# A change to a kernel

A Trainium2 kernel in raw Bass for eight cores. Each change is traced through the code before it is run; then its result is given, and at the end why.

## The inputs

From the reference program:

~~~python
kernel_name = 'mk_conv_attn_hybrid_d2_conv_nchw96_83e6d9'
~~~

The reference program's inputs, by name, type and shape, before any split over the cores:

~~~text
x: float32 [8, 96, 56, 56]
L0_conv_w_qkv: float32 [288, 96]
L0_conv_b_qkv: float32 [288]
L0_conv_w_dm: float32 [49, 64, 7, 7]
L0_conv_b_dm: float32 [49]
L0_conv_bias_table: float32 [49, 3]
L0_conv_w_proj: float32 [96, 96]
L0_conv_b_proj: float32 [96]
L1_attn_Wqkv: float32 [96, 288]
L1_attn_bqkv: float32 [288]
L1_attn_Wff: float32 [96, 96]
L1_attn_bff: float32 [96]
L1_ffn_W1: float32 [384, 96]
L1_ffn_b1: float32 [384]
L1_ffn_W2: float32 [96, 384]
L1_ffn_b2: float32 [96]
~~~

## The kernel

This version passes the check below. Parts that the changes do not touch are left out, as marked.

~~~python
import concourse.bass as bass
from concourse import mybir
from contextlib import ExitStack
F32, F32R, BF16 = mybir.dt.float32, mybir.dt.float32r, mybir.dt.bfloat16
F16, F8 = mybir.dt.float16, mybir.dt.float8e5
ALU = mybir.AluOpType
ACT = mybir.ActivationFunctionType
AX = mybir.AxisListType
CORES = 8
C, H, W = 96, 56, 56
N = H * W
NH, HD, WIN = 3, 32, 7
NO = WIN * WIN
PAD = WIN // 2
HP, WP = H + 2 * PAD, W + 2 * PAD
CA = C + 1
ROWS2 = H // 2
ROWP = HP // 2
NP = 7
TILES = 15
PN = ROWP * TILES
XN = HP * TILES
MN = ROWS2 * (W // 4)
YT = 4
ZERO, HALF, TWO, MTWO, ONE, MONE, INF = range(NP)
GROUPS = (2, 2, 2, 2, 2, 2, 1)
GSCALE = (-1.0 / 2, 32.0 / 45, 1.0 / 36, -1.0 / 60, -1.0 / 3, 1.0 / 9, 1.0)
XF_OPS = 12
# ... lines 29 to 35 stand in the diff
KDVE = (MTWO, MONE, INF)
KACT = (ZERO, HALF, TWO, ONE)
LAST_EV = 8
LAST_LG = 3
T = 4
TAPS_OF = {"P": (0, 4), "Q": (4, 3), "R": (7, 4)}
XT = 11
QK_ROWS = ((0, 9), (9, 8))
T = 4
QW = T + WIN - 1
NQ = QW * QW
NB1 = W // T
NB = NB1 * NB1
HB = NB // 2
UNITS = NH * 4
SEG, LEAD = 131, 30
NCH = 7
CP = N // NCH
CB = NB // NCH
SR = CP // W + 2 * PAD
VR = 6
# ... lines 57 to 59 left out
STRIPS = 5
PT = CP // 4
LH, LD = 6, 16
FF = 3
CHAIN = 4
NW = 16
AV = (("value_sum", 0, 0), ("windows", 0, 2), ("windows", 0, 3), ("project", 1), ("tok_split", 2),
      ("value_sum", 0, 1), ("tok_n", 2), ("residual", 1), ("windows", -1, 0), ("value_sum", 0, 2), ("tok_t", 1),
      ("value_sum", 0, 3), ("windows", -1, 1), ("gram", 2))
ONCE = {0: [("soft_max", UNITS - 2)], 1: [("soft_exp", UNITS - 2)], 2: [("probs", UNITS - 2)],
        3: [("soft_max", UNITS - 1)], 4: [("soft_exp", UNITS - 1), ("strip", 5)], 6: [("probs", UNITS - 1)],
        8: [("strip", 6)]}
SLOT = (("ln2_n", 1), ("attn", 0), ("hidden", 2, 0), ("ln2", 0), ("q_bf16", 1), ("hidden", 2, 1),
        ("hidden", 2, 2), ("ffn_out", 3), ("xq", 1), ("ffn_bias", 3))
# ... lines 74 to 131 stand in the diff
            if 0 <= t < NCH:
                if what == "windows":
                    out += [("windows", t * 7 + q) for q in range(*ZSUB[m[0]]) if t * 7 + q >= 6]
                elif what == "value_sum":
                    out += [("value_sum", t * ZG + m[0])] + ONCE.get(t * ZG + m[0], [])
                else:
                    out.append((what, t, *m))
    out.append(("gram_sum",))
    out += [("chain", c) for c in range(CHAIN)]
    for k in range(NCH + 3):
        for what, behind, *m in SLOT:
            if what == "attn":
                out += [("attn", t) for t in (range(2) if k == 0 else (k + 1,)) if t < NCH]
            elif 0 <= k - behind < NCH:
                out.append((what, k - behind, *m))
    return out
ORDER = order()
def build(nc, x_d, w_qkv, b_qkv, w_dm, b_dm, table, w_proj, b_proj, wqkv1, bqkv1, wff, bff,
          w1, b1, w2, b2, out_d):
    ctx = ExitStack()
    with ctx:
# ... lines 153 to 156 left out
        PS = [ctx.enter_context(nc.psum_tensor(f"bank{b}", [128, 512], F32)) for b in range(8)]
# ... lines 158 to 161 left out
        prep_ps = PS[7]
        win_ps, z_ps = (PS[2], PS[0], PS[1]), PS[6:8]
        proj_ps, tok1_ps, gram_ps = PS[5], PS[3], PS[4]
# ... lines 165 to 167 left out
        ident = sb("ident", [128, 128])
        identb = sb("identb", [128, 128], BF16)
# ... lines 170 to 172 left out
        lg = sb("lg", [2 * NO, T, MN])
        ev = sb("ev", [2 * NO, 7, MN])
        ex = sb("ex", [HB, 2, 8, NO])
        exw = sb("exw", [HB, 4, T * (SEG + 1)])
        ah = sb("ah", [128, NB, NH * T * T], F16)
        al = sb("al", [128, NB, NH * T * T], F16)
        gst = sb("gst", [C, NCH, 6]); gmv = sb("gmv", [C, 2]); gdv = sb("gdv", [C, 4])
        tst = sb("tst", [PT, 2, 4, 6]); tmv = sb("tmv", [PT, 2, 4, 2]); trs = sb("trs", [PT, 2, 4])
        mx = sb("mx", [HB, 2, 8]); sm = sb("sm", [HB, 2, 8]); rs = sb("rs", [HB, 2, 8])
        mhalf = sb("mhalf", [128, 4])
        wqk = sb("wqk", [CA, NH, 2 * HD])
        wv = sb("wv", [C, CA])
        wpt = sb("wpt", [C, C])
        ph = sb("ph", [CA, NH, C])
        bo = sb("bo", [2 * NO, NH]); bdm = sb("bdm", [2 * NO, 1])
# ... lines 188 to 198 left out
        with ExitStack() as conv_ctx:
# ... lines 200 to 202 left out
            pl = conv_ctx.enter_context(nc.sbuf_tensor("pl", [128, NP, PN], F32))
            qkh, qkl = (conv_ctx.enter_context(nc.sbuf_tensor(n, [128, NP, PN], F32R)) for n in ("qkh", "qkl"))
            wch, wcl = (conv_ctx.enter_context(nc.sbuf_tensor(n, [128, 2 * NP - 1, YT * 2 * NO], F32R))
                        for n in ("wch", "wcl"))
        vh = sb("vh", [NQ, VR, 4, 128], F16)
        vl = sb("vl", [NQ, VR, 4, 128], F16)
        strips = [sb(f"strip{t}", [CA, NB1 * SR * QW]) for t in range(STRIPS)]
        assert 2 * VR * 4 * 128 * 2 + 2 * NB1 * SR * QW * 4 <= (6 + 4 + 2 + NP) * PN * 4
        z_sb = sb("z_sb", [CA, 2, CB * NH * T * T])
# ... lines 212 to 234 left out
        s_b2q = ws[0:C, 1233:1234].bitcast(F8)[:, 0:1]
        s_w1b = ws[:, 1240:1384].bitcast(BF16).rearrange("p (m c) -> p m c", m=FF)
        s_w2b = ws[0:C, 1384:1576].bitcast(BF16)
        dm_n = KH * WIN
        s_ah = ah[:, :, :].rearrange("p b n -> p (b n)").bitcast(F32)
        s_raw = s_ah[0:NO, 0:dm_n * WIN]
        s_ring = s_ah[0:NO, 0:WSLOTS * KH * (WIN + 2)].rearrange("p (k n) -> p k n", k=WSLOTS)
        s_tap = al[:, :, :].rearrange("p b n -> p (b n)").bitcast(F32)[0:NO, 0:WIN * KH * (WIN + 2)]
        s_tap = s_tap.rearrange("p (k n) -> p k n", k=WIN)
        s_mix = lg[0:NO, :, :].rearrange("p x n -> p (x n)")[:, 0:3 * dm_n].rearrange("p (k n) -> p k n", k=3)
        names = """
         x_in0 x_in1 w_dm_in w_qk_in w_in const_ok dm_pad_ok wqk_pe wqk_ok wt_pe wch_ok wcl_ok tap_ok ring_ok comb_ok
# ... lines 247 to 253 stand in the diff
         attn_mm t1_ok t1_t q8_ok qb_ok xq_t xq_ok
         hid_mm h16_ok h16b_ok h16c_ok h8_ok y_mm y16_ok y16b_ok o_ok out_ok0 out_ok1"""
        S = {n: ctx.enter_context(nc.semaphore(n)) for n in names.split()}
        (x_in0, x_in1, w_dm_in, w_qk_in, w_in, const_ok, dm_pad_ok, wqk_pe, wqk_ok, wt_pe, wch_ok, wcl_ok, tap_ok, ring_ok, comb_ok,
# ... lines 258 to 264 stand in the diff
         attn_mm, t1_ok, t1_t, q8_ok, qb_ok, xq_t, xq_ok,
         hid_mm, h16_ok, h16b_ok, h16c_ok, h8_ok, y_mm, y16_ok, y16b_ok, o_ok, out_ok0, out_ok1) = \
            [S[n] for n in names.split()]
        out_ok, x_in = (out_ok0, out_ok1), (x_in0, x_in1)
        N_CONST_GN, N_CONST_QK, N_CONST, N_WIN, N_ALL = 3, 9, 15, 17, 20
        xp_v = xp[:, :].rearrange("p (r c) -> p r c", c=WP)
        x1_rows = x1[:, :].rearrange("p (r c) -> p r c", c=W)
        XN_ROWS = ((0, 32), (32, H))
        def product(h, k):
            return NP * h + k
        def raw_bank(n):
            return raw_ps[n] if n < len(raw_ps) else raw_ps[0]
        def conv_bank(gg):
            return conv_ps[gg % 3][0:2 * NO, 0:MN]
        def conv_released(e, gg):
            h, k = divmod(gg, NP)
# ... lines 281 to 286 left out
        def tap(x0, x1):
            return s_tap[:, x0:x1, KH:KH * (WIN + 1)]
        def mix(n0, n1):
            return s_mix[:, n0:n1, :]
        def turned(k, grp):
            if k in (ZERO, INF):
                return s_tap[:, 3 if k == INF else 4 * grp, :]
            return s_ring[:, (2 * (k - HALF) + grp) % WSLOTS, :]
        def combined(k, grp):
            n = (2 * (k - HALF) + grp) % WSLOTS
            return s_ring[:, n:n + 1, KH:KH * (WIN + 1)]
        def wt_bank(k, grp):
            return wt_ps[weight(k, grp) % 2][:, 0:YT * 2 * NO]
        def diagonal(slot, vy):
            flat = exw[:, slot * 2 + vy, 0:T * (SEG + 1)]
            return flat.rearrange("p (x s) -> p x s", s=SEG + 1)[:, :, LEAD:LEAD + WIN * QW]\
                .rearrange("p x (i j) -> p x i j", j=QW)[:, :, :, 0:WIN]
        def unit(g):
            return g // 2 % 2, g // 4, g % 2
        def lt_bank(g):
            return PS[6] if g % 2 and g < UNITS - 2 else PS[3]
        def lg_v(g, x):
            half, h, a = unit(g)
            return lg[:, x, (2 * a + half) * HB:(2 * a + half + 1) * HB]
        def probs_v(t, g, vy):
            half, h, a = unit(g)
            n0 = h * T * T + (2 * a + vy) * T
            return t[0:NQ, half * HB:(half + 1) * HB, n0:n0 + T]
        def probs_bank(g, vy):
            return lt_bank(g) if vy else pt_ps
        def probs_ps(g, vy):
            return probs_bank(g, vy)[0:NQ, 0:T * HB].rearrange("p (b x) -> p b x", x=T)
# ... lines 319 to 322 left out
        def run(stages):
            for what, *a in ORDER:
                if what in stages:
                    stages[what](*a)
        block = ctx.enter_context(nc.Block())
        @block.sync
        def _(e):
# ... lines 330 to 332 left out
            for dst, src in (
                    (s_qkv, w_qkv.rearrange("(m o) c -> o m c", m=3)),
                    (wqk[C:CA, :, 0:HD], b_qkv[0:C].rearrange("(a h o) -> a h o", a=1, h=NH)),
                    (wqk[C:CA, :, HD:2 * HD], b_qkv[C:2 * C].rearrange("(a h o) -> a h o", a=1, h=NH))):
                e.dma_start(dst, src, allow_slow_non_contiguous=True).then_inc(w_qk_in, 16)
            e.dma_start(s_raw, w_dm.rearrange("o c y x -> o (c y x)")).then_inc(w_dm_in, 16)
            for dst, src in (
                    (bo[0:NO, :], table), (bo[NO:2 * NO, :], table),
                    (bdm[0:NO, :], b_dm.rearrange("(o a) -> o a", a=1)),
                    (bdm[NO:2 * NO, :], b_dm.rearrange("(o a) -> o a", a=1)),
# ... lines 343 to 349 left out
                e.dma_start(dst, src, allow_slow_non_contiguous=True).then_inc(w_in, 16)
# ... lines 351 to 353 left out
            run({"ffn_out": ffn_out})
# ... lines 355 to 357 left out
        def _(e):
            made = [0]
            def const(ins):
                ins.then_inc(const_ok, 1)
                made[0] += 1
                e.wait_ge(const_ok, made[0])
# ... lines 364 to 372 left out
            const(e.memset(ident[:, :], 0.0))
            const(e.affine_select(out=ident[:, :], in_=ident[:, :], compare_op=ALU.not_equal, fill=1.0, base=0,
# ... lines 375 to 380 left out
            const(e.memset(bass.AP(pl, INF * PN + TILES - 1, [[NP * PN, 128], [TILES, ROWP]]), 0.0))
            assert made[0] == N_CONST_QK
            const(e.memset(exw[:, :, :], 0.0))
            const(e.tensor_copy(identb[:, :], ident[:, :]))
            const(e.memset(mask[:, :], float(LD) ** -0.5))
            blocks(mask, LD)
            const(e.memset(bfr[0:C, :], 0.0))
            assert made[0] == N_CONST
            e.wait_ge(gn_var2, 1)
            e.tensor_scalar(gdv[:, 3:4], gdv[:, 3:4], 1e-5, None, ALU.add).then_inc(geps_ok, 1)
            e.wait_ge(geps_ok, 1)
            e.tensor_tensor(gdv[:, 3:4], gdv[:, 3:4], mhalf[0:C, 0:1], ALU.pow).then_inc(gn_rs, 1)
            e.wait_ge(tap_ok, 3)
            e.memset(s_ring.rearrange("p k (y c) -> p k y c", c=KH)[:, :, 0:WIN + 2:WIN + 1, :], 0.0).then_inc(ring_ok, 1)
            def strip_part(t):
                if t == 0:
                    e.wait_ge(qk_lo, NP * NH)
                    const(e.memset(vh[:, :, :, CA:128], 0.0))
# ... lines 399 to 405 stand in the diff
                dst = strip_buf[t % STRIPS].rearrange("p (b y x) -> p b y x", y=SR, x=QW)
                e.tensor_copy(dst, src).then_inc(strip_ok, 1)
                if t == 2:
                    const(e.memset(tok[:, :, :, C:CA], 1.0))
                    const(e.memset(thl[:, 0, :, :, CA:128], 0.0))
                    const(e.memset(thl[:, 1, :, :, CA:128], 0.0))
                    assert made[0] == N_ALL
            def rstd(n):
                e.wait_ge(mv_ok, n + 1)
                e.tensor_scalar(trs[:, n % 2, :], tmv[:, n % 2, :, 1], 1e-5, None, ALU.add).then_inc(eps_ok, 1)
                e.wait_ge(eps_ok, n + 1)
                e.tensor_tensor(trs[:, n % 2, :], trs[:, n % 2, :], mhalf[0:PT, :], ALU.pow).then_inc(trs_ok, 1)
# ... lines 418 to 421 left out
            def ffn_out(t):
# ... lines 423 to 425 left out
                e.tensor_tensor(xo[:, t % 2, :], x1[:, t * CP:(t + 1) * CP], y16, ALU.add).then_inc(o_ok, 1)
            run({"strip": strip_part, "tok_t": rstd, "tok_split": tok_split,
                 "ln2": lambda t: rstd(NCH + t), "ffn_out": ffn_out})
        @block.tensor
        def _(e):
            e.wait_ge(const_ok, N_CONST_GN)
# ... lines 432 to 435 left out
            e.wait_ge(const_ok, N_CONST_QK)
            e.wait_ge(w_qk_in, 16 * 3)
            for m in range(2):
                e.transpose(PS[6 + m][0:C, 0:C], s_qkv[:, m, :], ident[0:C, 0:C]).then_inc(wqk_pe, 1)
            def weights(k):
                if k in (ZERO, INF):
                    e.wait_ge(tap_ok, 1 if k == ZERO else 2)
                    e.wait_ge(dm_pad_ok, 1)
                else:
                    e.wait_ge(comb_ok, COMB_READY[k])
                    e.wait_ge(ring_ok, 1)
                for grp in range(GROUPS[k]):
                    n = weight(k, grp)
                    if n >= 2:
                        e.wait_ge(wcl_ok, n - 1)
                    for yy in range(2 * YT):
# ... lines 452 to 457 stand in the diff
                    e.wait_ge(wqk_ok, 3)
                    e.wait_ge(gn_var2, 1)
                    e.wait_ge(xn_ok, 1 if n < 2 else 2)
                if g >= 3:
                    e.wait_ge(raw_ok, g if h else 1)
                r0, r1 = RAW[n]
                for f in range(2):
                    last = e.matmul(raw_bank(g)[64 * f:64 * f + 64, 0:(r1 - r0) * WP], wqk[:, h, :],
                                    xp_v[:, 2 * r0 + f:2 * r1:2, :], start=True, stop=True)
                last.then_inc(raw_mm, 1)
            def conv(h, k, part):
                gg = product(h, k)
                if part == 0:
                    if h == 0:
                        e.wait_ge(wcl_ok, weight(k, GROUPS[k] - 1) + 1)
# ... lines 473 to 475 left out
                for y in range(YT):
                    for term, (wt, src) in enumerate(((wch, qkh), (wch, qkl), (wcl, qkh))):
                        rhs = bass.AP(src, k * PN + y * TILES + part, [[NP * PN, 128], [TILES, 2], [2 * TILES, NB1], [1, NB1]])
                        last = e.matmul(conv_bank(gg), wt[:, weight(k, part), y * 2 * NO:(y + 1) * 2 * NO], rhs,
                                        start=(part == 0 and y == 0 and term == 0),
                                        stop=(part == GROUPS[k] - 1 and y == YT - 1 and term == 2))
                if part == GROUPS[k] - 1:
                    last.then_inc(conv_ok, 1)
            def prep(n):
                b = prep_ps
                if n == 0:
                    e.wait_ge(w_in, 16 * NW)
                    e.wait_ge(const_ok, N_CONST)
                else:
                    e.wait_ge(prep_ok, n)
                if n == 0:
                    ins = e.transpose(b[0:C, 0:C], s_proj, ident[0:C, 0:C])
                elif n == 1:
                    ins = e.transpose(b[0:C, 0:CA], wa[:, 0:C], ident[0:CA, 0:CA])
                elif n < 2 + FF:
                    e.wait_ge(quant_ok2, 1)
                    ins = e.transpose(b[0:C, 0:64].bitcast(BF16), s_w1b[:, n - 2, :], identb[:, :])
                elif n < 2 + 2 * FF:
                    m = n - 2 - FF
                    ins = e.transpose(b[:, 0:C // 2].bitcast(BF16), s_w2b[:, m * 128:(m + 1) * 128],
                                      identb[0:C, 0:C])
                else:
                    h = n - 2 - 2 * FF
                    ins = e.matmul(b[0:CA, 0:C], wv[h * HD:(h + 1) * HD, :], wpt[h * HD:(h + 1) * HD, :],
                                   start=True, stop=True)
                ins.then_inc(prep_pe, 1)
            def soft_max(g):
                e.wait_ge(lg_ok, LAST_LG * (g // 4 + 1))
                e.wait_ge(ev_free, len(KDVE) * (g // 4 + 1))
                if g == UNITS - 1:
                    e.wait_ge(al_ok, 2 * g)
                elif g >= 2:
                    e.wait_ge(al_ok, 2 * g - 2)
                for x in range(T):
                    last = e.transpose(lt_bank(g)[0:HB, x * 2 * NO:(x + 1) * 2 * NO], lg_v(g, x),
                                       ident[0:2 * NO, 0:2 * NO])
# ... lines 517 to 523 stand in the diff
                    o0 = LEAD - QW * (2 * (g % 2) + vy)
                    for px in range(T):
                        o = px * SEG + o0
                        last = e.transpose(probs_bank(g, vy)[0:NQ, px:T * (HB - 1) + px + 1:T],
                                           exw[:, g % 2 * 2 + vy, o:o + NQ], ident[0:HB, 0:HB])
                    last.then_inc(pt_ok, 1)
            def windows(q):
                t = q // 7
                if q % 7 == 0:
                    strip_wait(e, t)
                if q == 0:
                    e.wait_ge(raw_ok, 4 * NH)
                elif q == 1:
                    conv_released(e, NP * NH - 3)
                elif q == 2:
                    conv_released(e, NP * NH - 2)
                else:
                    e.wait_ge(vl_ok, q - 2)
                for b in range(4):
                    by, bx = (4 * q + b) // NB1 - 2 * t, (4 * q + b) % NB1
                    o = (bx * SR + T * by) * QW
                    last = e.transpose(win_ps[q % 3][0:NQ, b * CA:(b + 1) * CA],
                                       strip_buf[t % STRIPS][:, o:o + NQ], ident[0:CA, 0:CA])
                last.then_inc(win_ok, 1)
            def value_sum(zg):
# ... lines 549 to 551 left out
                e.wait_ge(al_ok, 2 * UNITS if 4 * q1 > HB else 2 * UNITS - 4)
                if zg >= 2:
                    e.wait_ge(z_ok, zg - 1)
                else:
                    e.wait_ge(prep_ok, 11)
                for q in range(q0, q1):
                    for b in range(4):
                        blk = 4 * q + b
                        o = (blk - 4 * q0) * NH * T * T
                        for n, (a, v) in enumerate(((ah, vh), (al, vh), (ah, vl))):
                            last = e.matmul(z_ps[zg % 2][:, o:o + NH * T * T], v[:, q % VR, b, :],
                                            a[0:NQ, blk, :], start=(n == 0), stop=(n == 2))
                last.then_inc(z_mm, 1)
            def project(t):
                e.wait_ge(z_ok, ZG * (t + 1))
                conv_released(e, NP * NH - 1)
                e.wait_ge(xt_t, max(t - 1, 0))
                zv = z_sb[:, t % 2, :].rearrange("p (b n) -> p b n", b=CB)
                for h in range(NH):
                    last = e.matmul(proj_ps[0:C, 0:CP], ph[:, h, :], zv[:, :, h * T * T:(h + 1) * T * T],
                                    start=(h == 0), stop=(h == NH - 1))
                last.then_inc(proj_ok, 1)
            def to_tokens(bank, t):
                for k in range(4):
                    last = e.transpose(bank[0:PT, k * C:(k + 1) * C],
                                       x1[:, t * CP + k * PT:t * CP + (k + 1) * PT], ident[0:C, 0:C])
                return last
            def tok_transpose(t):
                e.wait_ge(x1_ok, t + 1)
                e.wait_ge(tok_ok, t)
                e.wait_ge(al_ok, 2 * UNITS)
                to_tokens(tok1_ps, t).then_inc(tok_t, 1)
            def gram(t):
# ... lines 585 to 587 left out
                for k in range(4):
                    e.transpose(tok_t_ps[0:CA, k * PT:(k + 1) * PT], tok[:, t % 2, k, :], ident[0:PT, 0:PT])
                e.wait_ge(tl_ok, t + 1)
                for k in range(4):
                    for n, (a, b) in enumerate(((0, 0), (0, 1), (1, 0))):
                        last = e.matmul(gram_ps[:, 0:CA], thl[:, t % 2, k, a, :], thl[:, t % 2, k, b, 0:CA],
                                        start=(t == 0 and k == 0 and n == 0),
                                        stop=(t == NCH - 1 and k == 3 and n == 2))
                last.then_inc(gram_ok, 1)
            def chain(c):
# ... lines 598 to 614 left out
            def xq_part(t):
                e.wait_ge(qb_ok, t + 1)
                for k in range(4):
                    last = e.transpose(token_ps[t % 2][0:C, k * PT // 2:(k + 1) * PT // 2].bitcast(BF16),
                                       qb[:, k, :], identb[0:PT, 0:PT])
                last.then_inc(xq_t, 1)
            def hidden(t, part):
                if part == 0:
                    e.wait_ge(xq_ok, t + 1)
                    for m in range(FF):
                        if t:
                            e.wait_ge(h16_ok, FF * (t - 1) + m + 1)
                        e.matmul(hid_ps[m][:, 0:CP], w1t[:, m * 128:(m + 1) * 128], xq[t % 2], start=True, stop=True)\
                         .then_inc(hid_mm, 1)
            def ffn_out(t):
                e.wait_ge(h8_ok, FF * (t + 1))
                e.wait_ge(y16_ok, t)
                for m in range(FF):
# ... lines 633 to 640 stand in the diff
            def copy(out, in_):
                return e.activation(out, in_, ACT.Copy)
            def scaled(out, in_, by):
                return e.activation(out, in_, ACT.Copy, scale=by)
            def single():
                src = s_raw.rearrange("p (c y x) -> p x y c", y=WIN, x=WIN)
                dst = s_tap.rearrange("p x (y c) -> p x y c", c=KH)[:, :, 1:WIN + 1, :]
                e.wait_ge(w_dm_in, 16)
                copy(dst[:, 0:5:4], src[:, 0:5:4]).then_inc(tap_ok, 1)
                copy(dst[:, 1:4], src[:, 1:4]).then_inc(tap_ok, 1)
                copy(dst[:, 5:7], src[:, 5:7]).then_inc(tap_ok, 1)
            def weights_high(k):
                for grp in range(GROUPS[k]):
                    e.wait_ge(wt_pe, weight(k, grp) + 1)
                    scaled(wch[:, weight(k, grp), :], wt_bank(k, grp), GSCALE[k]).then_inc(wch_ok, 1)
            def raw(h, n):
# ... lines 657 to 661 left out
                src = bass.AP(raw_bank(g), 0, [[512, 128], [1, 6], [WP, r1 - r0], [T, TILES]])
                copy(dx[:, :, r0 * TILES:r1 * TILES].rearrange("p s (r n) -> p s r n", n=TILES), src)\
                    .then_inc(raw_ok, 1)
            def qk(h, k):
                gg = product(h, k)
                e.wait_ge(xf_ok, XF_OPS * h + XF_READY[k])
                if h:
                    e.wait_ge(conv_ok, gg - NP + 1)
                copy(qkh[:, k, :], pl[:, k, :]).then_inc(qk_hi, 1)
            def evac(h, k):
                if k in KACT:
                    e.wait_ge(conv_ok, product(h, k) + 1)
                    e.wait_ge(ev_ok, LAST_EV * h)
                    if k == ONE:
                        e.wait_ge(ev_free, len(KDVE) * h + 1)
                    slot = {ZERO: 0, HALF: 1, TWO: 2, ONE: 2}[k]
                    copy(ev[:, slot, :], conv_bank(product(h, k))).then_inc(ev_act, 1)
            def quantise():
                e.wait_ge(w_in, 16 * NW)
# ... lines 681 to 707 stand in the diff
                for vy in range(2):
                    e.wait_ge(pt_ok, 2 * g + vy + 1)
                    copy(probs_v(ah, g, vy), probs_ps(g, vy)).then_inc(ah_ok, 1)
            def windows(q):
                e.wait_ge(win_ok, q + 1)
                if q == 0:
                    e.wait_ge(const_ok, N_WIN)
                if q >= VR:
                    e.wait_ge(z_mm, group_of_quad(q - VR) + 1)
                copy(vh[:, q % VR, :, 0:CA], win_v(q)).then_inc(vh_ok, 1)
            def value_sum(zg):
                t, sub = divmod(zg, ZG)
                e.wait_ge(z_mm, zg + 1)
                if sub == 0 and t >= 2:
                    e.wait_ge(proj_ok, t - 1)
                n0, n1 = (4 * NH * T * T * b for b in ZSUB[sub])
                copy(z_sb[:, t % 2, n0:n1], z_ps[zg % 2][0:CA, 0:n1 - n0]).then_inc(z_ok, 1)
            def tok_split(t):
# ... lines 726 to 728 left out
                else:
                    e.wait_ge(const_ok, N_ALL)
                copy(thl[:, t % 2, :, 0, 0:CA], tok[:, t % 2, :, :]).then_inc(th_ok, 1)
            def gram(t):
# ... lines 733 to 741 left out
                    e.wait_ge(hid_mm, FF * (t - 1))
                copy(xq[t % 2], token_ps[t % 2][0:C, 0:CP // 2].bitcast(BF16)).then_inc(xq_ok, 1)
            def hidden(t, m):
                f = FF * t + m
                e.wait_ge(hid_mm, f + 1)
                e.wait_ge(h8_ok, max(f - 1, 0))
                h = h16[:, f % 2, :]
                copy(h, hid_ps[m][:, 0:CP]).then_inc(h16_ok, 1)
                if m < FF - 1:
                    e.wait_ge(h16_ok, f + 1)
                    e.activation(h, h, ACT.Relu, bias=b1q[:, m:m + 1]).then_inc(h16b_ok, 1)
            def ffn_out(t):
# ... lines 754 to 760 stand in the diff
        def _(e):
            e.memset(s_tap.rearrange("p k (y c) -> p k y c", c=KH)[:, :, 0:WIN + 2:WIN + 1, :], 0.0).then_inc(dm_pad_ok, 1)
            for k in range(NCH):
                if k in (0, NCH // 2):
                    e.wait_ge(x_in[k // 3], 16)
                last = e.bn_stats(gst[:, k, :], x1[:, k * CP:(k + 1) * CP])
            last.then_inc(gst_ok, 1)
            e.wait_ge(gst_ok, 1)
            e.bn_aggr(gmv[:, :], gst[:, :, :]).then_inc(gn_st, 1)
            e.wait_ge(gn_mm, 1)
            e.tensor_copy(gdv[:, 0:1], gn_ps[0:C, 0:1]).then_inc(gn_mean, 1)
            e.wait_ge(gn_mean, 1)
            e.tensor_tensor(gdv[:, 1:2], gmv[:, 0:1], gdv[:, 0:1], ALU.subtract).then_inc(gn_mean, 1)
            e.wait_ge(gn_mean, 2)
            e.scalar_tensor_tensor(gdv[:, 2:3], gdv[:, 1:2], gdv[:, 1:2], gmv[:, 1:2], ALU.mult, ALU.add)\
# ... lines 776 to 778 left out
            scale = float(HD) ** -0.5
            e.wait_ge(w_qk_in, 16 * 3)
            e.tensor_scalar(wqk[C:CA, :, 0:HD], wqk[C:CA, :, 0:HD], scale, None, ALU.mult).then_inc(wqk_ok, 1)
            e.wait_ge(wqk_pe, 1)
            e.tensor_scalar(wqk[0:C, :, 0:HD], PS[6][0:C, 0:C].rearrange("p (h o) -> p h o", h=NH), scale,
                            None, ALU.mult).then_inc(wqk_ok, 1)
            e.wait_ge(wqk_pe, 2)
            e.tensor_copy(wqk[0:C, :, HD:2 * HD], PS[7][0:C, 0:C].rearrange("p (h o) -> p h o", h=NH))\
             .then_inc(wqk_ok, 1)
            e.wait_ge(gn_rs, 1)
            for r0, r1 in XN_ROWS:
                e.tensor_scalar(xp_v[0:C, PAD + r0:PAD + r1, PAD:PAD + W], x1_rows[:, r0:r1, :], gdv[:, 0:1],
                                gdv[:, 3:4], ALU.subtract, ALU.mult).then_inc(xn_ok, 1)
            mixes = [0]
            def mixed(out, a, by, b):
# ... lines 794 to 796 left out
                e.scalar_tensor_tensor(out, a, by, b, ALU.mult, ALU.add).then_inc(comb_ok, 1)
            def combine(k):
                first, by = {HALF: (0.25, 0.5), TWO: (4.0, 2.0), MTWO: (4.0, -2.0), ONE: (1.0, 1.0),
                             MONE: (1.0, -1.0)}[k]
                if k in (HALF, TWO, ONE):
# ... lines 802 to 804 left out
                if k == HALF:
                    e.wait_ge(ring_ok, 1)
                elif 2 * (k - HALF) >= WSLOTS:
# ... lines 808 to 811 left out
            def weights_low(k):
                for grp in range(GROUPS[k]):
                    n = weight(k, grp)
                    e.wait_ge(wch_ok, n + 1)
                    e.scalar_tensor_tensor(wcl[:, n, :], wt_bank(k, grp), GSCALE[k], wch[:, n, :].bitcast(F32),
                                           ALU.mult, ALU.subtract).then_inc(wcl_ok, 1)
            steps = [0]
            def stepped(out, a, by, b):
# ... lines 820 to 822 left out
                e.scalar_tensor_tensor(out, a, by, b, ALU.mult, ALU.add).then_inc(xf_ok, 1)
            def flat(t, a, b):
                return t[:, a:b, :].rearrange("p s n -> p (s n)")
            def transform(h, step):
                if h:
                    e.wait_ge(qk_lo, NP * (h - 1) + XF_FREE[step])
                if step == 0:
                    for r0, r1, n in (((0, 16, 2), (16, ROWP, 4)) if h == 0 else ((0, ROWP, 4),)):
# ... lines 831 to 833 left out
                        stepped(pl[:, ZERO:HALF + 1, c], gx[:, 0:2, c], -4.0, gx[:, 2:4, c])
                        stepped(pl[:, ZERO, c], pl[:, ZERO, c], -0.5, pl[:, HALF, c])
                elif step == 1:
                    stepped(flat(rx, 0, 2), flat(gx, 1, 3), -0.5, flat(gx, 2, 4))
                    stepped(pl[:, TWO, :], rx[:, 0, :], 2.0, rx[:, 1, :])
# ... lines 839 to 844 left out
                else:
                    g0, g2 = (gx[:, n, :].rearrange("p (r n) -> p r n", n=TILES) for n in (0, 2))
                    w1, w2 = (pl[:, n, :].rearrange("p (r n) -> p r n", n=TILES)[:, :, 0:TILES - 1]
                              for n in (HALF, INF))
                    stepped(w2, g2[:, :, 0:TILES - 1], -4.0, g0[:, :, 1:TILES])
                    stepped(w2, w1, -0.5, w2)
            def bias():
                e.wait_ge(w_in, 16 * NW)
                e.tensor_scalar(bo[:, :], bo[:, :], bdm[:, 0:1], None, ALU.add).then_inc(bias_ok, 1)
            def quantise():
# ... lines 855 to 864 left out
            def prep(n):
                e.wait_ge(prep_pe, n + 1)
                b = prep_ps
# ... lines 868 to 877 left out
                ins.then_inc(prep_ok, 1)
            def qk(h, k):
                e.wait_ge(qk_hi, product(h, k) + 1)
                e.tensor_tensor(qkl[:, k, :], pl[:, k, :], qkh[:, k, :].bitcast(F32), ALU.subtract).then_inc(qk_lo, 1)
            def evac(h, k):
# ... lines 883 to 889 left out
                e.wait_ge(conv_ok, product(h, k) + 1)
                if k == MTWO:
                    e.wait_ge(ev_act, len(KACT) * h + 3)
                    e.tensor_tensor(c, e2, m, ALU.add).then_inc(ev_ok, 1)
                    e.tensor_tensor(d, e2, m, ALU.subtract).then_inc(ev_free, 1)
                    e.wait_ge(ev_ok, n0 + 1)
                    e.tensor_tensor(v0, c, eh, ALU.add).then_inc(ev_ok, 1)
                    e.wait_ge(ev_free, n1 + 1)
                    e.scalar_tensor_tensor(v1, d, 4.0, eh, ALU.mult, ALU.add).then_inc(ev_ok, 1)
                    e.wait_ge(ev_ok, n0 + 2)
                    e.tensor_tensor(v0, v0, e0, ALU.add).then_inc(ev_ok, 1)
                    e.scalar_tensor_tensor(c, c, 16.0, eh, ALU.mult, ALU.add).then_inc(ev_ok, 1)
                    e.wait_ge(ev_ok, n0 + 3)
                    e.scalar_tensor_tensor(d, d, 64.0, eh, ALU.mult, ALU.add).then_inc(ev_ok, 1)
                elif k == MONE:
# ... lines 905 to 907 left out
                    e.scalar_tensor_tensor(a, m, bh, e1, ALU.add, ALU.add).then_inc(ev_ok, 1)
                    e.scalar_tensor_tensor(e1, e1, bh, m, ALU.add, ALU.subtract).then_inc(ev_free, 1)
                    e.wait_ge(lt_ok, 4 * h)
                    e.wait_ge(comb_ok, COMB_READY[MONE])
                    e.wait_ge(ev_ok, n0 + 7)
                    e.tensor_tensor(lg[:, 0, :], v0, a, ALU.add).then_inc(lg_ok, 1)
                    e.wait_ge(ev_free, n1 + 2)
                    e.scalar_tensor_tensor(lg[:, 1, :], v1, 0.5, e1, ALU.mult, ALU.add).then_inc(lg_ok, 1)
                    e.scalar_tensor_tensor(lg[:, 2, :], c, 0.25, a, ALU.mult, ALU.add).then_inc(lg_ok, 1)
                    e.scalar_tensor_tensor(d, d, 0.125, e1, ALU.mult, ALU.add).then_inc(ev_ok, 1)
                else:
                    e.wait_ge(ev_ok, n0 + 8)
                    e.tensor_tensor(lg[:, 3, :], d, m, ALU.add).then_inc(ev_free, 1)
            def soft_max(g):
# ... lines 922 to 946 stand in the diff
                    e.tensor_tensor(probs_v(al, g, vy), probs_ps(g, vy), probs_v(ah, g, vy), ALU.subtract)\
                     .then_inc(al_ok, 1)
            def windows(q):
                e.wait_ge(vh_ok, q + 1)
                e.tensor_tensor(vl[:, q % VR, :, 0:CA], win_v(q), vh[:, q % VR, :, 0:CA], ALU.subtract)\
                 .then_inc(vl_ok, 1)
            def residual(t):
                e.wait_ge(proj_ok, t + 1)
                e.wait_ge(xb_ok, 1)
                for br in range(2):
                    o = t * CP + br * T * W
                    rows = x1[:, o:o + T * W].rearrange("p (y b x) -> p b y x", b=NB1, x=T)
                    pv = proj_ps[0:C, br * T * W:(br + 1) * T * W].rearrange("p (b y x) -> p b y x", b=NB1, x=T)
                    last = e.tensor_tensor(rows, pv, rows, ALU.add)
                last.then_inc(x1_ok, 1)
            def token_stats(n, bank):
                for k in range(4):
                    last = e.bn_stats(tst[:, n % 2, k, :], bank[0:PT, k * C:(k + 1) * C])
                last.then_inc(st_ok, 1)
                e.wait_ge(st_ok, n + 1)
                for k in range(4):
                    last = e.bn_aggr(tmv[:, n % 2, k, :], tst[:, n % 2, k, :])
                last.then_inc(mv_ok, 1)
            def normalise(n, bank, out, done, **kw):
                e.wait_ge(trs_ok, n + 1)
                for k in range(4):
                    last = e.tensor_scalar(out[:, k, 0:C], bank[0:PT, k * C:(k + 1) * C], tmv[:, n % 2, k, 0:1],
                                           trs[:, n % 2, k:k + 1], ALU.subtract, ALU.mult, **kw)
                last.then_inc(done, 1)
            def tok_transpose(t):
                e.wait_ge(tok_t, t + 1)
                token_stats(t, tok1_ps)
            def tok_n(t):
# ... lines 980 to 982 left out
                normalise(t, tok1_ps, tok[:, t % 2, :, :], tok_ok)
# ... lines 984 to 986 left out
            def chain(c):
# ... lines 988 to 991 left out
                elif c == 1:
                    ins = e.tensor_tensor(kv, b[0:C, 0:C], mask[:, :], ALU.mult)
                elif c == 2:
                    ins = e.tensor_copy(r_m, b[0:C, 0:C])
                else:
                    ins = e.tensor_tensor(m_m[:, :], b[0:CA, 0:C], bfr[:, :], ALU.add)
                ins.then_inc(chain_ok, 1)
            def attn(t):
                e.wait_ge(attn_mm, t + 1)
                v = x1[:, t * CP:(t + 1) * CP]
                e.tensor_tensor(v, attn_ps[t % 2][0:C, 0:CP], v, ALU.add).then_inc(t1_ok, 1)
# ... lines 1003 to 1008 left out
            def hidden(t, m):
# ... lines 1010 to 1017 left out
                else:
                    e.tensor_scalar(h, h, b1q[:, m:m + 1], 0.0, ALU.add, ALU.max).then_inc(h16c_ok, 1)
                    e.wait_ge(h16c_ok, t + 1)
                e.tensor_copy(h8[:, t % 2, m, :], h, saturate=False).then_inc(h8_ok, 1)
            def ffn_bias(t):
                e.wait_ge(y16_ok, t + 1)
                e.tensor_scalar(y16, y16, b2q[:, 0:1], None, ALU.add).then_inc(y16b_ok, 1)
            run({"comb": combine, "w": weights_low, "xf": transform, "bias": bias, "quantise": quantise, "prep": prep, "qk": qk,
                 "evac": evac, "soft_max": soft_max, "soft_exp": soft_exp, "probs": probs, "windows": windows,
                 "residual": residual, "tok_t": tok_transpose, "tok_n": tok_n, "gram_sum": gram_sum, "chain": chain,
# ... lines 1028 to 1031 left out
def kernel(**inputs):
# ... lines 1033 to 1037 left out
    for name in _INS:
# ... lines 1039 to 1042 left out
        args.append(nc.dram_tensor(f"in_{name}", shape, mybir.dt.from_np(a.dtype), kind="ExternalInput").ap())
    args.append(nc.dram_tensor("out_0", (1, C, H, W), F32, kind="ExternalOutput").ap())
# ... lines 1045 to 1047 left out
~~~

## The check

Each version is built for the chip and then run in the instruction-level simulator with its race detector on. The run must end, and the outputs must be finite and agree with the reference within bounds. A version can fail by a data race, a semaphore race, a deadlock, NaN or inf, wrong values, a read of memory that it has not written, or a refusal by the build. The simulator fills memory that was never written with NaN and refuses most reads of bytes that still belong to an earlier tile. The race detector takes semaphore waits and drains, with what follows from them, as order. Queue order serves between TensorE's matmuls and transposes, except in the row-tile case below; on another engine it does not order a compute instruction's write after an earlier compute instruction's read, whatever the distance. It also counts as data races, when nothing orders them, two engines on one PSUM bank and 32-partition quadrant, reads included; two matmuls from different row tiles of one tiling mode into one bank and quadrant; and two Pool instructions in which different Q7 cores both read or both write the same 16 partitions, the cores being counted from each operand's start partition. A wait on an engine's compute instruction covers its earlier compute instructions. Most reads of SBUF or PSUM bytes last written under another tensor's name are refused, padding included.

## Change 1, to the kernel above

~~~diff
--- before.py
+++ after.py
@@ -29,7 +29,6 @@
 XF_READY = (6, 5, 8, 9, 12, 13, 15)
 XF_FREE = (2, 4, 6, 7)
 COMB_READY = {HALF: 4, TWO: 8, MTWO: 10, ONE: 14, MONE: 16}
-EXP_HEADS = 2
 RAW = ((0, 8), (8, 16), (16, 24), (24, 31))
 KH = 2 * HD
 WSLOTS = 8
@@ -74,58 +73,49 @@
 def group_of_quad(q):
     return q // 7 * ZG + (q % 7) // 2
 def order():
-    out = [("single",), ("comb", HALF), ("w", ZERO)] + [("raw", 0, n) for n in range(4)]
-    out += [("xf", 0, 0), ("qk", 0, 0), ("w", HALF), ("qk", 0, 1), ("comb", TWO)]
+    out = [("spin", 0, 18), ("single",), ("w", ZERO)] + [("raw", 0, n) for n in range(4)]
+    out += [("xf", 0, 0), ("qk", 0, 0), ("comb", HALF), ("w", HALF), ("qk", 0, 1), ("comb", TWO)]
     early = {(0, 0): [("xf", 0, 1)], (0, 1): [("xf", 0, 2)], (0, 2): [("xf", 0, 3)], (0, 5): [("xf", 1, 0)],
              (1, 0): [("xf", 1, 1)], (1, 5): [("xf", 2, 0)], (2, 0): [("xf", 2, 1)]}
     late = {(0, 0): [("comb", MTWO)], (0, 1): [("comb", ONE)], (0, 2): [("comb", MONE), ("bias",)],
-            (0, 3): [("raw", 1, 0), ("raw", 1, 1)], (0, 4): [("raw", 1, 2), ("raw", 1, 3)],
-            (1, 1): [("xf", 1, 2)], (1, 4): [("xf", 1, 3)], (2, 1): [("xf", 2, 2)], (2, 4): [("xf", 2, 3)],
-            (2, 5): [("strip", 0), ("strip", 1)]}
-    mid = {(1, 2): [("raw", 2, 0)], (1, 3): [("raw", 2, 2)]}
-    soft = {(1, 0): ("soft_max", 0), (1, 1): ("soft_exp", 0), (2, 0): ("soft_max", 1), (2, 1): ("soft_exp", 1),
-            (3, 0): ("soft_max", 2), (3, 1): ("soft_exp", 2), (4, 0): ("soft_exp", 3)}
-    soft2 = {(2, 0): ("probs", 0), (3, 0): ("probs", 1), (3, 1): ("soft_max", 3), (4, 0): ("probs", 2),
-             (4, 1): ("probs", 3)}
+            (0, 3): [("raw", 1, 1)], (0, 4): [("raw", 1, 3)], (1, 1): [("xf", 1, 2)], (1, 2): [("raw", 2, 1)],
+            (1, 3): [("raw", 2, 3), ("xf", 1, 3)], (2, 1): [("xf", 2, 2)], (2, 3): [("xf", 2, 3)],
+            (2, 4): [("strip", 0), ("strip", 1)]}
+    mid = {(0, 3): [("raw", 1, 0)], (0, 4): [("raw", 1, 2)], (1, 2): [("raw", 2, 0)], (1, 3): [("raw", 2, 2)]}
     prep = 0
     for h in range(NH):
         for k in range(NP):
             out.append(("conv", h, k, 0))
-            out += early.get((h, k), [])
             if h or k:
                 out.append(("evac", h - (k == 0), (k - 1) % NP))
-            for part in range(2):
-                if part and GROUPS[k] == 2:
-                    out += mid.get((h, k), [])
-                    out.append(("conv", h, k, 1))
-                for table in (soft, soft2):
-                    if h and (k, part) in table:
-                        what, u = table[k, part]
-                        out.append((what, 4 * h - 4 + u))
-            ahead = NP * h + k + 2
+            out += early.get((h, k), [])
+            if h and 1 <= k < 5:
+                out.append(("soft_max", 4 * h - 5 + k))
+            out += mid.get((h, k), [])
+            if GROUPS[k] == 2:
+                out.append(("conv", h, k, 1))
             if h == 0 and k + 2 < NP:
                 out.append(("w", k + 2))
-            if ("xf", h, 3) in late.get((h, k), []) or ("xf", h, 2) in late.get((h, k), []):
-                out += late[h, k]
+            ahead = NP * h + k + 2
             if ahead < NP * NH:
                 out.append(("qk", *divmod(ahead, NP)))
-            if ("xf", h, 3) not in late.get((h, k), []) and ("xf", h, 2) not in late.get((h, k), []):
-                out += late.get((h, k), [])
-            if (h, k) in mid:
-                what, hh, n = mid[h, k][0]
-                out.append((what, hh, n + 1))
+            if h and 1 <= k < 5:
+                out.append(("soft_exp", 4 * h - 5 + k))
+            if h and 2 <= k < 6:
+                out.append(("probs", 4 * h - 6 + k))
+            out += late.get((h, k), [])
             if h == 1 and k == 0:
                 out.append(("quantise",))
             elif h and prep < 11:
                 out.append(("prep", prep))
                 prep += 1
-            if h == NH - 1 and k == 6:
-                out.append(("windows", 0))
+    out += [("turn", 0), ("windows", 0)]
     out += [("evac", NH - 1, INF)]
     out += [("strip", t) for t in range(2, 5)]
     g = UNITS - 4
-    out += [("windows", 1), ("windows", 2), ("soft_max", g), ("soft_max", g + 1), ("windows", 3), ("soft_exp", g),
-            ("windows", 4), ("probs", g), ("soft_exp", g + 1), ("windows", 5), ("probs", g + 1)]
+    out += [("turn", 1), ("turn", 2), ("spin", 1, 8), ("soft_max", g), ("soft_max", g + 1), ("windows", 1),
+            ("spin", 1, 16), ("soft_exp", g), ("turn", 3), ("probs", g), ("windows", 2), ("soft_exp", g + 1),
+            ("turn", 4), ("windows", 3), ("probs", g + 1), ("turn", 5), ("windows", 4), ("windows", 5)]
     for k in range(NCH + 2):
         for what, behind, *m in AV:
             t = k - behind
@@ -247,7 +237,7 @@
          quant_ok quant_ok2 prep_pe prep_ok bias_ok
          gst_ok gn_st gn_mm gn_mean gn_var gn_var2 geps_ok gn_rs xn_ok xb_ok raw_mm raw_ok xf_ok
          qk_hi qk_lo conv_ok ev_act ev_free ev_ok lg_ok
-         lt_ok mx_ok sub_ok ex_ok sm_ok rs_ok exw_ok exw1_ok pt_ok ah_ok al_ok
+         lt_ok mx_ok sub_ok ex_ok sm_ok rs_ok exw_ok pt_ok ah_ok al_ok
          strip_ok win_ok vh_ok vl_ok z_mm z_ok proj_ok x1_ok
          tok_t st_ok mv_ok eps_ok trs_ok tok_ok th_ok tl_ok gram_ok xt_t
          gs_ok chain_mm chain_ok
@@ -258,7 +248,7 @@
          quant_ok, quant_ok2, prep_pe, prep_ok, bias_ok,
          gst_ok, gn_st, gn_mm, gn_mean, gn_var, gn_var2, geps_ok, gn_rs, xn_ok, xb_ok, raw_mm, raw_ok, xf_ok,
          qk_hi, qk_lo, conv_ok, ev_act, ev_free, ev_ok, lg_ok,
-         lt_ok, mx_ok, sub_ok, ex_ok, sm_ok, rs_ok, exw_ok, exw1_ok, pt_ok, ah_ok, al_ok,
+         lt_ok, mx_ok, sub_ok, ex_ok, sm_ok, rs_ok, exw_ok, pt_ok, ah_ok, al_ok,
          strip_ok, win_ok, vh_ok, vl_ok, z_mm, z_ok, proj_ok, x1_ok,
          tok_t, st_ok, mv_ok, eps_ok, trs_ok, tok_ok, th_ok, tl_ok, gram_ok, xt_t,
          gs_ok, chain_mm, chain_ok,
@@ -399,7 +389,7 @@
                     const(e.memset(vl[:, :, :, CA:128], 0.0))
                     assert made[0] == N_WIN
                 elif 1 < t < STRIPS:
-                    e.wait_ge(conv_ok, NP * NH)
+                    e.wait_ge(al_ok, 2 * UNITS - 4)
                 elif t >= STRIPS:
                     e.wait_ge(win_ok, 7 * (t - STRIPS + 1))
                 src = bass.AP(xp, 2 * T * t * WP, [[HP * WP, CA], [T, NB1], [WP, SR], [1, QW]])
@@ -452,6 +442,16 @@
                         last = e.transpose(wt_bank(k, grp)[:, yy * NO:(yy + 1) * NO],
                                            turned(k, grp)[:, yy * KH:yy * KH + 2 * KH], ident[0:NO, 0:NO])
                     last.then_inc(wt_pe, 1)
+            def spin(late, count):
+                if late:
+                    e.wait_ge(prep_ok, 11)
+                else:
+                    e.wait_ge(const_ok, N_CONST)
+                for n in range(count):
+                    e.matmul((prep_ps if late else tok1_ps)[:, 0:256], identb[:, :], ident[:, :].bitcast(BF16),
+                             start=True, stop=True)
+            def turn(q):
+                windows(q)
             def raw(h, n):
                 g = 4 * h + n
                 if h == 0:
@@ -517,7 +517,6 @@
                 last.then_inc(lt_ok, 1)
             def probs(g):
                 e.wait_ge(exw_ok, g + 1)
-                e.wait_ge(exw1_ok, g + 1)
                 if g:
                     e.wait_ge(al_ok, 2 * g - 1)
                 for vy in range(2):
@@ -633,8 +632,9 @@
                     last = e.matmul(y_ps[0:C, 0:CP], w2t[:, m, :], h8[:, t % 2, m, :],
                                     start=(m == 0), stop=(m == FF - 1))
                 last.then_inc(y_mm, 1)
-            run({"w": weights, "raw": raw, "conv": conv, "prep": prep, "soft_max": soft_max, "probs": probs, "windows": windows,
-                 "value_sum": value_sum, "project": project, "tok_t": tok_transpose, "gram": gram, "chain": chain,
+            run({"spin": spin, "turn": turn, "w": weights, "raw": raw, "conv": conv, "prep": prep, "soft_max": soft_max, "probs": probs,
+                 "windows": lambda q: windows(q) if q >= VR else None, "value_sum": value_sum, "project": project,
+                 "tok_t": tok_transpose, "gram": gram, "chain": chain,
                  "attn": attn, "ln2": ln2, "xq": xq_part, "hidden": hidden, "ffn_out": ffn_out})
         @block.scalar
         def _(e):
@@ -681,27 +681,8 @@
                 e.wait_ge(xn_ok, len(XN_ROWS))
                 e.activation(x1[:, :], x1[:, :], ACT.Identity, bias=bp[:, 0:1]).then_inc(xb_ok, 1)
             def soft_max(g):
-                if g < 4 * EXP_HEADS:
-                    e.wait_ge(mx_ok, g + 1)
-                    e.wait_ge(exw_ok, max(g - 1, 0))
-                    e.wait_ge(exw1_ok, max(g - 1, 0))
-                    for n in range(8):
-                        last = e.activation(ex[:, g % 2, n, :], lt_bank(g)[0:HB, n * NO:(n + 1) * NO], ACT.Exp,
-                                            bias=mx[:, g % 2, n:n + 1])
-                else:
-                    e.wait_ge(sub_ok, g - 4 * EXP_HEADS + 1)
-                    last = e.activation(ex[:, g % 2, :, :], ex[:, g % 2, :, :], ACT.Exp)
-                last.then_inc(ex_ok, 1)
-            def soft_exp(g):
-                e.wait_ge(rs_ok, g + 1)
-                if g == 0:
-                    e.wait_ge(const_ok, N_CONST)
-                e.wait_ge(pt_ok, max(2 * g - 2, 0))
-                dst = diagonal(g % 2, 1)
-                for px in range(T):
-                    last = e.activation(dst[:, px], ex[:, g % 2, 2 * px, :].rearrange("p (i j) -> p i j", j=WIN),
-                                        ACT.Copy, scale=rs[:, g % 2, 2 * px:2 * px + 1])
-                last.then_inc(exw1_ok, 1)
+                e.wait_ge(sub_ok, g + 1)
+                e.activation(ex[:, g % 2, :, :], ex[:, g % 2, :, :], ACT.Exp).then_inc(ex_ok, 1)
             def probs(g):
                 if g == 0:
                     e.wait_ge(wcl_ok, 2 * NP - 1)
@@ -754,7 +735,7 @@
                 e.wait_ge(y_mm, t + 1)
                 e.wait_ge(o_ok, t)
                 copy(y16, y_ps[0:C, 0:CP]).then_inc(y16_ok, 1)
-            run({"single": single, "w": weights_high, "raw": raw, "qk": qk, "evac": evac, "quantise": quantise, "soft_max": soft_max, "soft_exp": soft_exp, "probs": probs,
+            run({"single": single, "w": weights_high, "raw": raw, "qk": qk, "evac": evac, "quantise": quantise, "soft_max": soft_max, "probs": probs,
                  "windows": windows, "value_sum": value_sum, "tok_split": tok_split, "gram": gram, "q_bf16": q_bf16,
                  "xq": xq_part, "hidden": hidden, "ffn_out": ffn_out})
         @block.vector
@@ -922,25 +903,25 @@
                 e.wait_ge(lt_ok, g + 1)
                 lt = lt_bank(g)[0:HB, 0:8 * NO].rearrange("p (x o) -> p x o", o=NO)
                 e.tensor_reduce(mx[:, g % 2, :], lt, axis=AX.X, op=ALU.max, negate=True).then_inc(mx_ok, 1)
-                if g >= 4 * EXP_HEADS:
-                    e.wait_ge(mx_ok, g + 1)
-                    e.wait_ge(exw_ok, g - 1)
-                    e.wait_ge(exw1_ok, g - 1)
-                    e.tensor_tensor(ex[:, g % 2, :, :], lt, mx[:, g % 2, :].unsqueeze(2).to_broadcast([HB, 8, NO]),
-                                    ALU.add).then_inc(sub_ok, 1)
+                e.wait_ge(mx_ok, g + 1)
+                e.wait_ge(exw_ok, max(g - 1, 0))
+                e.tensor_tensor(ex[:, g % 2, :, :], lt, mx[:, g % 2, :].unsqueeze(2).to_broadcast([HB, 8, NO]),
+                                ALU.add).then_inc(sub_ok, 1)
             def soft_exp(g):
                 e.wait_ge(ex_ok, g + 1)
                 e.tensor_reduce(sm[:, g % 2, :], ex[:, g % 2, :, :], axis=AX.X, op=ALU.add).then_inc(sm_ok, 1)
                 e.wait_ge(sm_ok, g + 1)
-                e.wait_ge(exw1_ok, max(g - 1, 0))
                 e.reciprocal(rs[:, g % 2, :], sm[:, g % 2, :]).then_inc(rs_ok, 1)
                 e.wait_ge(rs_ok, g + 1)
                 if g == 0:
                     e.wait_ge(const_ok, N_CONST)
                 e.wait_ge(pt_ok, max(2 * g - 2, 0))
-                e.tensor_tensor(diagonal(g % 2, 0), ex[:, g % 2, 1:8:2, :].rearrange("p x (i j) -> p x i j", j=WIN),
-                                rs[:, g % 2, 1:8:2].unsqueeze(2).unsqueeze(3).to_broadcast([HB, T, WIN, WIN]),
-                                ALU.mult).then_inc(exw_ok, 1)
+                for vy in range(2):
+                    last = e.tensor_tensor(
+                        diagonal(g % 2, vy),
+                        ex[:, g % 2, 1 - vy:8:2, :].rearrange("p x (i j) -> p x i j", j=WIN),
+                        rs[:, g % 2, 1 - vy:8:2].unsqueeze(2).unsqueeze(3).to_broadcast([HB, T, WIN, WIN]), ALU.mult)
+                last.then_inc(exw_ok, 1)
             def probs(g):
                 for vy in range(2):
                     e.wait_ge(ah_ok, 2 * g + vy + 1)
~~~

### Trace

1. Hunks in order.
 - `EXP_HEADS` removed.
 - `order()` rewritten: new `spin` and `turn`; `comb HALF`, `raw`, `xf`, `strip` and the softmax stages move.
 - Semaphore `exw1_ok` dropped from both name lists.
 - Pool strips 2..4 wait on `al_ok` 20, not `conv_ok` 21.
 - TensorE gains `spin` (PS[3] early, PS[7] late) and `turn`; `probs` loses its `exw1_ok` wait; `windows` acts only for q >= 6.
 - ACT `soft_max` becomes one in-place Exp of `ex`; ACT `soft_exp` is gone.
 - DVE `soft_max` always subtracts into `ex`; DVE `soft_exp` writes both `exw` diagonals.

2. Start of the order. `single`, then `w ZERO` ahead of `comb HALF`. `weights(ZERO)` waits `tap_ok` 1 and `dm_pad_ok`, and reads taps 0 and 4 only, which the first ACT copy `dst[:, 0:5:4]` makes. No combine is needed. `w HALF` waits `comb_ok` 4, and `comb HALF` stands before it on DVE. The later combines stay in order (TWO 8, MTWO 10, ONE 14, MONE 16), each listed before its `w`: MTWO in late (0,0) with `w 3` at k=1, ONE in late (0,1) with `w 4` at k=2, MONE in late (0,2) with `w 5` at k=3.

3. Is an `xf` step now behind a `qk` that needs it? `qk` on DVE waits ACT, which waits `XF_OPS*h + XF_READY[k]`.
 - h=0: qk(0,2) at (0,0) follows early xf step 1; qk(0,4) at (0,2) follows step 2 from (0,1); qk(0,6) at (0,4) follows step 3 from (0,2).
 - h=1: qk(1,0) at (0,5) follows early xf(1,0); qk(1,2) at (1,0) follows early xf(1,1); qk(1,4) at (1,2) follows late (1,1); qk(1,6) at (1,4) follows late (1,3).
 - h=2: qk(2,4) at (2,2) follows late (2,1); qk(2,6) at (2,4) follows late (2,3).
 The reverse waits `XF_FREE` (2, 4, 6, 7 past 7*(h-1)) name earlier `qk` items. No cycle.

4. Raw moves. raw(1,0) in mid (0,3) waits `raw_ok` 4; raw(1,1) in late (0,3) waits 5; raw(1,3) ends in late (0,4), before xf(1,0) at (0,5). raw(2,3) in late (1,3) precedes xf(2,0) at (1,5). The opening waits of ACT `raw` are left out. xf(1,3) still follows raw(2,*), as before; it reads `gx` and `pl`, while ACT writes `dx`.

5. Conv banks. `conv_bank` rotates by three: conv(1,0) is gg=7 and needs product 4, evacuated by ACT at (0,5); conv(1,2) needs product 6, evacuated at (1,0). ACT evac of ONE needs `ev_free` 3h+1, from evac MTWO at (h,4). evac(1,MONE) on DVE waits `lt_ok` 4, and soft_max(0..3) stand at (1,1)..(1,4), before (1,6).

6. Softmax, first trips. Unit g = 4h-5+k for `soft_max` and `soft_exp`, 4h-6+k for `probs`. PE soft_max(0) at (1,1) waits `lg_ok` 3 and `ev_free` 3, completed by evac(0,INF) at (1,0). soft_max(1) at (1,2) uses PS[6]. soft_max(2) at (1,3) waits `al_ok` 2, from probs(0) at (1,2); it rewrites PS[3]. Middle: soft_max(4) at (2,1) waits 6, probs(2) at (1,4). Tail: soft_max(8) waits 14, soft_max(9) waits 16, both satisfied by (2,5). soft_max(10) waits 18 and soft_max(11) waits 22, each after its probs in the order.

7. Does anything overwrite `ex`, `mx`, `sm` or `rs` while it is still read? DVE sub(g) writes `ex[g%2]` after `exw_ok` g-1, so soft_exp(g-2) has finished, and ACT Exp(g-2) precedes that through `ex_ok`. `mx[g%2]` is rewritten after `lt_ok` g+1, which follows `al_ok` 2g-2 and hence DVE's older subtraction. `rs` and `sm` are rewritten after that same `exw_ok` wait. The DVE same-engine read of `mx` has `wait_ge(mx_ok, g + 1)`; the Trainium skill calls same-engine waits often required.

8. Lost waits. `exw1_ok` guarded ACT's half of `exw`. Both halves are now DVE writes, and `last.then_inc(exw_ok)` on the second covers the first; PE `probs` waits `exw_ok` g+1. Slot reuse in `exw` keeps `pt_ok` 2g-2, and the zero fill keeps `const_ok` at g==0. ACT no longer reads `lt_bank`; DVE's PSUM read finishes before `sub_ok`, `ex_ok`, `exw_ok`, so PE's vy=1 transposes into that bank are ordered. Odd rows 1:8:2 go to vy=0 and even rows 0:8:2 to vy=1, matching the former `2 * px`. The new operand has the shape already used for vy=0, and the subtraction has one PSUM tensor.

9. Strips. Strips 0 and 1 still rest on `qk_lo` 21; qk(2,6) at (2,4) precedes them. Does `al_ok` 20 order strips 2..4 after the convolutions that read the conv buffers? `al_ok` 20 is probs(9), fed by PE transposes issued after conv(2,6). The Trainium skill says matmuls complete in program order, so every conv has ended. Does it block? probs(9) needs windows 0..3 at most, all from strip 0 (t = q//7 = 0). No cycle.

10. `turn` and `windows`. PE does q=0..5 in `turn`, q>=6 in the lambda; ACT and DVE still list 0..5 in order. turn(1) and turn(2) wait on release of products 18 and 19, evacuated at (2,5) and (2,6). turn(3) waits `vl_ok` 1, with DVE windows(0) earlier; turn(4) waits 2, windows(1) earlier; turn(5) waits 3, windows(2) earlier. The inner name `windows` resolves to the function, not to the lambda.

11. `spin`. The operands are bf16 identity and `ident` viewed as bf16, [128,256]; output is 256 fp32 columns, half a bank. Both inputs are covered by `const_ok` 15 (9 plus exw, identb, mask, two in blocks, bfr). Pool reaches 15 before its `gn_var2` wait. The late spin writes PS[7] after `prep_ok` 11, and eleven preps are listed (six in h=1, five in h=2); the next PS[7] user is value_sum on the same engine.

12. Is anyone still reading PS[3] during the early spin? The wqk transposes use PS[6] and PS[7]. The bank of `gn_ps` is left out, as are `wt_ps`, `raw_ps` and `pt_ps`. If `gn_ps` were PS[3], DVE's variance read could collide with the spin, since only `const_ok` is awaited. No printed line places it there; `raw` waits `gn_var2`, which fits a raw bank. Later PS[3] writers are PE with start=True.

13. Weighing: every traced wait refers to an item earlier in the common order, and every reused buffer has a closing wait. The riskiest new access is the early spin in PS[3], whose other tenants are partly unprinted; for the softmax rewrite, `last.then_inc(exw_ok, 1)` closes the exposure. The forecast is that the version passes, with a PSUM conflict as the residual risk.

Verdict before the run: it passes the check (chance of passing: 84 in 100).

### Result

The version passed the check. It also gave the right result on a Trainium2 chip.

## Why change 1 passed

A near version deadlocked:

~~~text
DeadlockException: Deadlock detected!
simulate(): machine quiescent with 21 timeline(s) still parked — deadlock:
  core 0 I-140: parked on SemWait { wait: SyncWait { sync_type: semaphore, id: 149, ant_name: Some("al_ok"), wait_mode: sem_ge_imm, wait_value: Some(24), wait_reg: None }, receive_overhead_ns: 35 }
  core 0 I-1434: parked on SemWait { wait: SyncWait { sync_type: semaphore, id: 150, ant_name: Some("strip_ok"), wait_mode: sem_ge_imm, wait_value: Some(3), wait_reg: None }, receive_overhead_ns: 12 }
[cut]
~~~

From that version to this one:

~~~diff
--- before.py
+++ after.py
@@ -390,5 +390,5 @@
                     assert made[0] == N_WIN
                 elif 1 < t < STRIPS:
-                    e.wait_ge(al_ok, 2 * UNITS)
+                    e.wait_ge(al_ok, 2 * UNITS - 4)
                 elif t >= STRIPS:
                     e.wait_ge(win_ok, 7 * (t - STRIPS + 1))
~~~

The place most easily broken is Pool's wait in `strip_part`. Strips 2 to 4 are listed before the softmax units whose `al_ok` counts they await, so the threshold must be reachable without strip 2.

UNITS is 12, so the kept line `e.wait_ge(al_ok, 2 * UNITS - 4)` asks for 20, the second increment of `probs(9)`. Before `probs(9)`, TensorE issues turns 0 to 4, all on strip 0 (`t = q // 7`). Strips 0 and 1 do not wait on `al_ok`. The wait is therefore met.

The near version asked for 24, which only `probs(11)` supplies. `ONCE` puts `probs(11)` after `value_sum` 6 (k=1, sub 2). `AV` puts `("windows", -1, 0)`, at k=1 the first windows of t=2, just before it. TensorE thus needs strip 2 before it reaches `probs(11)`.

The message matches: I-140, likely Pool's strip 2, waits for `al_ok` 24, and I-1434, likely TensorE's windows(14), waits for `strip_ok` 3. The body of `strip_wait` is not printed. The rule that decides it is in the code: each queue runs in order, and a count issued behind the waiter's own dependent never comes.

The wait also puts the strip writes after all convolutions: probs(9)'s transposes follow conv(2,6), and the PSUM page of the Trainium skill says matmuls complete in program order.

The trace in hindsight. Step 9 decided it: `al_ok` 20 belongs to `probs(9)`, which needs strip 0 alone.

Step 9 is false in "windows 0..3 at most": TensorE issues `turn(4)` before `probs(9)`, so windows 0 to 4, still all from strip 0.

Step 13 is false in "every traced wait refers to an item earlier in the common order": strips 2 to 4 are listed before `probs(8)` and `probs(9)`, whose counts they await.

Step 8 is false in "ACT no longer reads `lt_bank`": ACT's `probs` still copies `probs_ps(g, 1)`, which lies in `lt_bank(g)`. Only its Exp stopped reading that bank, and the copy is ordered by `pt_ok` before it and `ah_ok` after it.

Step 12's PS[3] doubt rested on left-out bank assignments; the passing run reported no conflict there. Step 11's "next PS[7] user is value_sum" also leans on the unprinted `pt_ps`.

To carry over. When a wait on one queue is moved to a count that another engine raises later in the shared order, find the item that supplies that exact count and list everything its queue must issue first. If any of that needs the waiter's own output, the kernel deadlocks.
